# A change to a kernel

A Trainium2 kernel in Tile for eight cores. Each change is traced through the code before it is run; then its result is given, and at the end why.

## The inputs

From the reference program:

~~~python
kernel_name = 'mk_hybrid_d1_jaxref_r8_f5436a'
~~~

The reference program's inputs, by name, type and shape, before any split over the cores:

~~~text
L0_attn_a_x: bfloat16 [1, 2048, 256]
L0_attn_a_w_q: bfloat16 [256, 256]
L0_attn_a_w_k: bfloat16 [256, 256]
L0_attn_a_w_v: bfloat16 [256, 256]
L0_attn_a_w_o: bfloat16 [256, 256]
L0_attn_b_weight_qkv: bfloat16 [768, 256]
L0_attn_b_weight_out: bfloat16 [256, 256]
L0_ffn_SU_ug: bfloat16 [256]
L0_ffn_SU_dp: bfloat16 [1024]
L0_ffn_Wscale_ug: bfloat16 [2048]
L0_ffn_Wscale_dp: bfloat16 [256]
L0_ffn_W_up: bfloat16 [1024, 256]
L0_ffn_W_gate: bfloat16 [1024, 256]
L0_ffn_W_down: bfloat16 [256, 1024]
~~~

## The kernel

This version passes the check below.

~~~python
import numpy as np
import ml_dtypes
from contextlib import ExitStack
import concourse.bass as bass
import concourse.tile as tile
from concourse import mybir
bf = mybir.dt.bfloat16
f32 = mybir.dt.float32
ACT = mybir.ActivationFunctionType
OP = mybir.AluOpType
ET = mybir.EngineType
ALL = ("core_a", "core_b", "hbm")
GROUPS = [list(range(8))]
EPS = 1e-5
SMAX = 0.1
KW = 544
def input_shard_spec():
    return {
        "L0_ffn_W_up": (ALL, None),
        "L0_ffn_W_gate": (ALL, None),
        "L0_ffn_W_down": (ALL, None),
        "L0_ffn_Wscale_dp": (ALL,),
        "L0_attn_b_weight_out": (ALL, None),
    }
def _hadamard(n):
    h = np.array([[1.0]])
    while h.shape[0] < n:
        h = np.block([[h, h], [h, -h]])
    return h
def kernel(tc, ins, outs):
    nc = tc.nc
    out = outs[0]
    x = ins["L0_attn_a_x"]
    b16 = ml_dtypes.bfloat16
    ctab_np = np.zeros((128, 384 + 64 + 128), np.float32)
    ctab_np[:, 448:576] = np.kron(np.eye(8), np.ones((16, 16)))
    ctab_np[:, 0:128] = np.eye(128)
    ctab_np[:, 128:256] = _hadamard(128)
    ctab_np[:, 256:384] = -_hadamard(128)
    for r in range(2):
        for i in range(16):
            ctab_np[64 * r + i, 384 + np.arange(4) * 16 + i] = 1.0
    ctab = nc.inline_tensor(ctab_np.astype(b16), name="ctab")
    h8_np = np.einsum("ab,po->pbao", _hadamard(8), np.eye(32) / 32).reshape(32, 2048)
    h8tab = nc.inline_tensor(h8_np.astype(b16), name="h8tab")
    m4_np = np.stack([((np.arange(128) // 16) % 4 == m) * 1.0 for m in range(4)], 1).astype(np.float32)
    eyetab = nc.inline_tensor(np.eye(128, dtype=np.float32), name="eyetab")
    m4tab = nc.inline_tensor(np.concatenate([m4_np, 0.25 * m4_np], 1), name="m4tab")
    kktab = nc.inline_tensor(np.arange(1024, dtype=np.float32)[None, :], name="kktab")
    qtok_np = (8 * np.arange(128)[None, :, None] + np.arange(8)[:, None, None]).astype(np.float32)
    qtab = nc.inline_tensor(qtok_np, name="qtab")
    mt_np = np.zeros((8, 128, 128), np.float32)
    for c in range(8):
        for r in range(2):
            for i in range(16):
                mt_np[c, 64 * r + i, :] = np.where(8 * i + c - np.arange(128) >= 0, 0.0, -30000.0)
    mtab = nc.inline_tensor(mt_np.astype(b16), name="mtab")
    pid = nc.sync.partition_id()
    with ExitStack() as st:
        cp = st.enter_context(tc.sbuf_pool(name="cp", bufs=1))
        wp = st.enter_context(tc.sbuf_pool(name="wp", bufs=3))
        pps = st.enter_context(tc.psum_pool(name="pps", bufs=2))
        ppa = st.enter_context(tc.psum_pool(name="ppa", bufs=1))
        ppm = st.enter_context(tc.psum_pool(name="ppm", bufs=1))
        turn = [0]
        def mm_tile(shape, dtype=f32, tg=None):
            if tg is None:
                turn[0] ^= 1
                tg = turn[0]
            return ppm.tile(shape, dtype, name="mm", tag="mm%d" % tg)
        ct = cp.tile([128, 576], bf, name="ct")
        m4 = cp.tile([128, 8], f32, name="m4")
        mT = cp.tile([128, 128], bf, name="mT")
        xo = cp.tile([128, 2, 256], bf, name="xo")
        xa_ = cp.tile([128, 256], bf, name="xa_")
        xr = cp.tile([128, 256], bf, name="xr")
        xs = [cp.tile([128, 256], bf, name="x%d" % g) for g in range(2)]
        wq = cp.tile([128, 2, 256], bf, name="wq")
        wk = cp.tile([128, 2, 256], bf, name="wk")
        wv = cp.tile([128, 2, 256], bf, name="wv")
        wo = cp.tile([128, 2, 256], bf, name="wo")
        def wview(name):
            return ins[name].rearrange("(c p) f -> p c f", p=128)
        def chunk_view(lo):
            return x[0, lo:lo + 1024, :].rearrange("(e p) d -> e p d", p=128)[bass.ds(pid, 1), :, :].rearrange("e p d -> p (e d)")
        xov = x[0].rearrange("(h i e) d -> i h e d", h=2, e=8)[:, :, bass.ds(pid, 1), :].rearrange("i h e d -> i h (e d)")
        nc.scalar.dma_start(out=xs[0][:], in_=x[0, 0:128, :])
        nc.sync.dma_start(out=xo[:, 0, :], in_=xov[:, 0, :])
        nc.scalar.dma_start(out=wk[:], in_=wview("L0_attn_a_w_k"))
        nc.sync.dma_start(out=xa_[:], in_=chunk_view(0))
        nc.scalar.dma_start(out=wq[:], in_=wview("L0_attn_a_w_q"))
        nc.sync.dma_start(out=xs[1][:], in_=x[0, 128:256, :])
        nc.scalar.dma_start(out=ct[:], in_=ctab[:, :])
        nc.sync.dma_start(out=xo[:, 1, :], in_=xov[:, 1, :])
        nc.sync.dma_start(out=wv[:], in_=wview("L0_attn_a_w_v"))
        nc.sync.dma_start(out=mT[:], in_=mtab[bass.ds(pid, 1), :, :].rearrange("e p f -> p (e f)"))
        nc.sync.dma_start(out=xr[:], in_=chunk_view(1024))
        wu = cp.tile([128, 2, 256], bf, name="wu")
        wd = cp.tile([32, 1024], bf, name="wd")
        wob = cp.tile([32, 256], bf, name="wob")
        h8 = cp.tile([32, 2048], bf, name="h8")
        wvb = cp.tile([128, 2, 256], bf, name="wvb")
        wsc = cp.tile([128, 2], bf, name="wsc")
        wsd = cp.tile([32, 1], bf, name="wsd")
        su = cp.tile([128, 2], bf, name="su")
        sdp = cp.tile([128, 8], bf, name="sdp")
        nc.gpsimd.dma_start(out=m4[:], in_=m4tab[:, :])
        eye32 = cp.tile([128, 128], f32, name="eye32")
        nc.sync.dma_start(out=wu[:, 0, :], in_=ins["L0_ffn_W_up"][:, :])
        nc.sync.dma_start(out=wu[:, 1, :], in_=ins["L0_ffn_W_gate"][:, :])
        nc.sync.dma_start(out=wd[:], in_=ins["L0_ffn_W_down"][:, :])
        nc.sync.dma_start(out=h8[:], in_=h8tab[:, :])
        nc.sync.dma_start(out=wob[:], in_=ins["L0_attn_b_weight_out"][:, :])
        nc.sync.dma_start(out=wvb[:], in_=ins["L0_attn_b_weight_qkv"].rearrange("(t c p) e -> t p c e", t=3, p=128)[2])
        with nc.allow_non_contiguous_dma(reason="small scale vectors"):
            nc.sync.dma_start(out=wsc[:], in_=ins["L0_ffn_Wscale_ug"].rearrange("(g c p) -> p g c", g=2, c=8)[:, :, bass.ds(pid, 1)].rearrange("p g c -> p (g c)"))
            nc.sync.dma_start(out=wsd[:], in_=ins["L0_ffn_Wscale_dp"].rearrange("(p f) -> p f", f=1))
            nc.sync.dma_start(out=su[:], in_=ins["L0_ffn_SU_ug"].rearrange("(c p) -> p c", p=128))
            nc.sync.dma_start(out=sdp[:], in_=ins["L0_ffn_SU_dp"].rearrange("(c p) -> p c", p=128))
        nc.sync.dma_start(out=wo[:], in_=wview("L0_attn_a_w_o"))
        nc.sync.dma_start(out=eye32[:], in_=eyetab[:, :])
        ident = ct[:, 0:128]
        Hm = ct[:, 128:256]
        Hn = ct[:, 256:384]
        same_head = ct[:, 448:576]
        irep = ct[:, 384:448].rearrange("p (m q) -> p m q", m=4)
        nhalf = cp.tile([128, 4], f32, name="nhalf")
        epst = cp.tile([128, 1], f32, name="epst")
        warm = cp.tile([128, 512], bf, name="warm")
        every = cp.tile([128, 8, 832], bf, name="every")
        kvl = [cp.tile([128, KW], bf, name="kv%d" % j) for j in range(2)]
        kvs = [cp.tile([128, KW], bf, name="kvs%d" % j) for j in range(2)]
        kvr = [cp.tile([128, 8 * KW], bf, name="kvr%d" % j) for j in range(2)]
        qm = [[cp.tile([128, 4, 128], bf, name="qm%d%d" % (h, g)) for g in range(2)] for h in range(2)]
        OW = [264, 256]
        og = [cp.tile([128, 8, OW[b]], bf, name="og%d" % b) for b in range(2)]
        xdt = [cp.tile([128, OW[b]], bf, name="xd%d" % b) for b in range(2)]
        bmax = cp.tile([128, 4], f32, name="bmax")
        rr = cp.tile([128, 2], f32, name="rr")
        sr = cp.tile([128, 2, 128], bf, name="sr")
        qs, qy = ([cp.tile([128, 2, 128], bf, name="%s%d" % (n, h)) for h in range(2)] for n in ("qs", "qy"))
        def kv_of(j):
            return (kvl[j], 0) if j < 2 else (kvr[j // 8], (j % 8) * KW)
        def kt(j, r, hg):
            t, o = kv_of(j)
            return t[64 * r:64 * r + 64, o + hg * 128:o + (hg + 1) * 128]
        def vaug(j, h):
            t, o = kv_of(j)
            return t[:, o + 256 + 17 * h:o + 288 + 17 * h]
        cols = [0]
        def mm(o, **kw):
            cols[0] += int(np.prod(o.shape[1:]))
            nc.tensor.matmul(o, **kw)
        def tr(o, i, idn):
            cols[0] += 128
            nc.tensor.transpose(o, i, idn)
        def ln_stats(src, mv):
            s6 = wp.tile([128, 6], f32, name="s6")
            nc.vector.bn_stats(s6[:], src)
            nc.vector.bn_aggr(mv, s6[:])
        def ln_rstd(mv, rs, n):
            ve = wp.tile([128, 4], f32, name="ve")
            nc.gpsimd.tensor_scalar(ve[:, 0:n], mv[:, 0:n, 1], EPS, 1.0, op0=OP.add, op1=OP.mult)
            nc.gpsimd.tensor_tensor(rs[:, 0:n], ve[:, 0:n], nhalf[:, 0:n], op=OP.pow)
        def norm_dve(dst, src, mv, rs, i):
            nc.vector.tensor_scalar(dst, src, mv[:, i, 0:1], rs[:, i:i + 1], op0=OP.subtract, op1=OP.mult)
        def transposes(src, tg=None):
            pt = mm_tile([128, 2, 128], bf, tg)
            for c in range(2):
                tr(pt[:, c, :], src[:, c * 128:(c + 1) * 128], ident)
            return pt
        def kv_mm(xnT, pk, pv, only="kv"):
            for hg in range(2 if "k" in only else 0):
                for c in range(2):
                    mm(pk[:, hg * 128:(hg + 1) * 128], lhsT=wk[:, c, hg * 128:(hg + 1) * 128], rhs=xnT[:, c, :], start=(c == 0), stop=(c == 1))
            for c in range(2 if "v" in only else 0):
                mm(pv[:, 0:256], lhsT=xnT[:, c, :], rhs=wv[:, c, :], start=(c == 0), stop=(c == 1))
        acc = []
        first = [[True] * 4, [True] * 4]
        def make_sets(b, j):
            n = 128 - max(0, 16 * (j - 8 * b))
            return [(b, j, (0,)), (b, j, (1,))] if n > 64 else [(b, j, (0, 1))]
        def emit_scores(s):
            b, j, hgs = s
            jd = j - 8 * b
            q0 = max(0, 16 * jd)
            n = 128 - q0
            ps = pps.tile([128, 2, 512], f32, name="ps", tag="ps")
            for hi, hg in enumerate(hgs):
                ov = [ps[:, r, hi * 4 * n:(hi + 1) * 4 * n].rearrange("p (m q) -> p m q", m=4) for r in range(2)]
                for r in range(2):
                    nc.tensor.matmul(ov[r], lhsT=kt(j, r, hg), rhs=qm[b][hg][64 * r:64 * r + 64, :, q0:128], start=True, stop=(jd < 0))
                if jd >= 0:
                    for r in range(2):
                        nc.tensor.matmul(ov[r][:, :, 0:16], lhsT=mT[64 * r:64 * r + 64, :], rhs=irep[64 * r:64 * r + 64, :, :], start=False, stop=True)
            w = len(hgs) * 4 * n
            pt = wp.tile([128, 2, 512], bf, name="pt", tag="pt", bufs=4)
            nc.scalar.activation(pt[:, :, 0:w], ps[:, :, 0:w], ACT.Exp)
            return pt
        def emit_pv(s, pt, last):
            b, j, hgs = s
            q0 = max(0, 16 * (j - 8 * b))
            n = 128 - q0
            for hi, hg in enumerate(hgs):
                for r in range(2):
                    for m in range(4):
                        h = hg * 8 + r * 4 + m
                        o = (hi * 4 + m) * n
                        nc.tensor.matmul(acc[b][32 * m:32 * m + 32, hg * 2 + r, q0:128], lhsT=vaug(j, h), rhs=pt[:, r, o:o + n],
                                         start=first[b][m], stop=last, skip_group_check=True, tile_position=(0, 32 * m))
                        first[b][m] = False
        def fill(s, n):
            b, j, hgs = s
            hg = hgs[-1]
            while n > 0:
                w = 2 if n > 128 else 1
                n -= 256
                nc.tensor.matmul(acc[b][0:32, hg * 2:hg * 2 + w, :], lhsT=warm[:, 0:32], rhs=warm[:, 0:w * 128], start=False, stop=False,
                                 skip_group_check=True, tile_position=(0, 0))
        done = set()
        xnk = {}
        def ones(dst):
            nc.gpsimd.memset(dst[:, 256:528].rearrange("p (h a) -> p h a", a=17)[:, :, 16:17], 1.0)
            nc.gpsimd.memset(dst[:, 528:KW], 1.0)
        def src_of(j):
            return {"a": xa_, "r": xr, 0: xs[0], 1: xs[1]}[j][:]
        def act_mean(src, nm):
            junk = wp.tile([128, 256], bf, name="junk")
            nc.scalar.activation(junk[:], src, ACT.Copy, scale=-1.0 / 256, accum_out=nm)
        def act_var(src, nm, ss):
            junk = wp.tile([128, 256], bf, name="junk")
            nc.scalar.activation(junk[:], src, ACT.Square, bias=nm, accum_out=ss)
        def rstd_ss(ss, rs):
            ve = wp.tile([128, 1], f32, name="ves")
            nc.gpsimd.tensor_scalar(ve[:], ss, 1.0 / 256, EPS, op0=OP.mult, op1=OP.add)
            nc.gpsimd.tensor_tensor(rs, ve[:], nhalf[:, 0:1], op=OP.pow)
        def norm_nm(eng, dst, src, nm, rs):
            eng.tensor_scalar(dst, src, nm, rs, op0=OP.add, op1=OP.mult)
        def chunk_T(j):
            pt = transposes(xnk[j])
            xnT = wp.tile([128, 2, 128], bf, name="xnTk")
            nc.vector.tensor_copy(xnT[:], pt[:])
            xnk[j] = xnT
        def v_evac(eng, dst, pk):
            eng(dst[:, 256:528].rearrange("p (h a) -> p h a", a=17)[:, :, 0:16], pk[:, 256:512].rearrange("p (h a) -> p h a", a=16))
        def chunk_KV(j):
            dst = kvl[j]
            pk = [mm_tile([128, 256], tg=t) for t in range(2)]
            for n in "kv":
                kv_mm(xnk[j], pk[0], pk[1], only=n)
                if n == "k":
                    nc.vector.tensor_copy(dst[:, 0:256], pk[0][:])
                else:
                    nc.vector.tensor_copy(dst[:, 256:528].rearrange("p (h a) -> p h a", a=17)[:, :, 0:16], pk[1][:].rearrange("p (h a) -> p h a", a=16))
            done.add(j)
        def bcast(dst, src):
            with tc.collective(replica_groups=GROUPS, shared_outs=[dst], sems=1) as cc:
                (recv,) = cc.sems
                inc = cc.remote_dma_broadcast_einops(dst, src, remote_sem=recv, repeat="R p f -> S p R f")
                cc.wait_inc(recv, inc, acquire=[dst])
        def share_kv(i):
            bcast(kvr[i][:].rearrange("p (r f) -> p r f", r=8), kvs[i][:])
            done.update(range(max(2, 8 * i), 8 * i + 8))
        def q_ln(h):
            mv = wp.tile([128, 1, 2], f32, name="mvq")
            rs = wp.tile([128, 1], f32, name="rsq")
            ln_stats(xo[:, h, :], mv[:, 0, :])
            ln_rstd(mv, rs, 1)
            return mv, rs
        def q_bound(h, g, yb):
            mm(yb[:, g, :], lhsT=sr[:, g, :], rhs=qy[h][:, g, :], start=True, stop=True, skip_group_check=True)
        def q_masked(h, g, src):
            nc.vector.tensor_tensor(qm[h][g][:], src[:, None, :].broadcast_to([128, 4, 128]), m4[:, 4:8, None].broadcast_to([128, 4, 128]), op=OP.mult)
        def q_flag():
            for h in range(2):
                yb = mm_tile([128, 2, 128])
                for g in range(2):
                    q_bound(h, g, yb)
                nc.vector.tensor_reduce(bmax[:, 2 * h:2 * h + 2], yb[:], axis=mybir.AxisListType.X, op=OP.max)
            nc.vector.tensor_reduce(xdt[0][:, 256:257], bmax[:], axis=mybir.AxisListType.X, op=OP.max)
            nc.vector.memset(xdt[0][:, 257:264], 0.0)
        def q_mm(xnT, outs_):
            for hg in range(2):
                for c in range(2):
                    mm(outs_[hg], lhsT=wq[:, c, hg * 128:(hg + 1) * 128], rhs=xnT[:, c, :], start=(c == 0), stop=(c == 1))
        def gen_weights():
            wsh = cp.tile([128, 832], bf, name="wsh")
            dg = wp.tile([128, 2, 128], bf, name="dg")
            wscf = wp.tile([128, 2], f32, name="wscf")
            suf = wp.tile([128, 2], f32, name="suf")
            wsdf = wp.tile([32, 1], f32, name="wsdf")
            dgd = wp.tile([32, 2048], bf, name="dgd")
            wvs = wp.tile([128, 2], f32, name="wvs")
            wvc = wp.tile([128, 2, 256], bf, name="wvc")
            yield "l"
            for g in range(2):
                nc.vector.scalar_tensor_tensor(gj[:, g, :], ga[:, g, :], 1.0, same_head, op0=OP.mult, op1=OP.mult, accum_out=rr[:, g:g + 1])
            for h in range(2):
                for g in range(2):
                    q2 = wp.tile([128, 2, 128], bf, name="q2")
                    nc.gpsimd.tensor_tensor(q2[:], qm[h][g][:, 0:2, :], qm[h][g][:, 2:4, :], op=OP.add)
                    nc.gpsimd.tensor_tensor(qs[h][:, g, :], q2[:, 0, :], q2[:, 1, :], op=OP.add)
                nc.gpsimd.tensor_tensor(qy[h][:], qs[h][:], qs[h][:], op=OP.mult)
            nc.vector.tensor_copy(wscf[:], wsc[:])
            nc.vector.tensor_scalar(suf[:], su[:], 1.0 / 16, None, op0=OP.mult)
            nc.vector.tensor_copy(wsdf[:], wsd[:])
            for g in range(2):
                nc.vector.tensor_scalar(dg[:, g, :], ident, wscf[:, g:g + 1], None, op0=OP.mult)
                nc.vector.tensor_scalar(sr[:, g, :], same_head, rr[:, g:g + 1], None, op0=OP.mult)
            yield "h"
            pt = mm_tile([128, 2, 2, 128])
            for g in range(2):
                for hf in range(2):
                    mm(pt[:, g, hf, :], lhsT=wu[:, g, hf * 128:(hf + 1) * 128], rhs=dg[:, g, :], start=True, stop=True)
            T = wp.tile([128, 2, 2, 128], bf, name="Tug")
            nc.vector.tensor_copy(T[:], pt[:])
            nc.vector.tensor_scalar(dgd[:], h8[:], wsdf[:, 0:1], None, op0=OP.mult)
            wug = wsh[:, 0:512].rearrange("p (g h i) -> p g h i", g=2, h=2)
            for hf in range(2):
                yield "h" if hf == 0 else "s"
                ph = mm_tile([128, 2, 128])
                mm(ph[:], lhsT=Hm, rhs=T[:, :, 0, :], start=True, stop=False)
                mm(ph[:], lhsT=(Hm if hf == 0 else Hn), rhs=T[:, :, 1, :], start=False, stop=True)
                nc.vector.tensor_scalar(wug[:, :, hf, :], ph[:], suf[:, hf:hf + 1], None, op0=OP.mult)
            yield "h"
            ln_stats(src_of("r"), mvr[:, 0, :])
            ln_rstd(mvr, rs["r"], 1)
            nc.vector.tensor_reduce(wvs[:], wvb[:], axis=mybir.AxisListType.X, op=OP.add)
            nc.vector.tensor_scalar(wvs[:], wvs[:], 1.0 / 256, None, op0=OP.mult)
            for c in range(2):
                nc.vector.tensor_scalar(wvc[:, c, :], wvb[:, c, :], wvs[:, c:c + 1], None, op0=OP.subtract)
            pd = mm_tile([128, 8, 32])
            for bb in range(8):
                mm(pd[:], lhsT=wd[:, bb * 128:(bb + 1) * 128], rhs=dgd[:, bb * 256:(bb + 1) * 256], start=(bb == 0), stop=(bb == 7))
                if bb % 2 and bb < 7:
                    yield "s"
            cur = wp.tile([128, 8, 32], bf, name="bf0")
            nc.vector.tensor_copy(cur[:], pd[:])
            yield "l"
            pw = mm_tile([128, 2, 32])
            for c in range(2):
                mm(pw[:, c, :], lhsT=wob[:, c * 128:(c + 1) * 128], rhs=ident[0:32, 0:32], start=True, stop=True)
            wobT = wp.tile([128, 2, 32], bf, name="wobT")
            nc.vector.tensor_copy(wobT[:], pw[:])
            yield "l"
            pd2 = mm_tile([128, 8, 32])
            mm(pd2[:], lhsT=Hm, rhs=cur[:], start=True, stop=True)
            norm_dve(xnk["r"][:], src_of("r"), mvr, rs["r"], 0)
            nc.vector.tensor_tensor(wsh[:, 512:768].rearrange("p (a o) -> p a o", a=8), pd2[:], sdp[:, :, None].broadcast_to([128, 8, 32]), op=OP.mult)
            yield "l"
            pw2 = mm_tile([128, 2, 32])
            for eh in range(2):
                for c in range(2):
                    mm(pw2[:, eh, :], lhsT=wvc[:, c, eh * 128:(eh + 1) * 128], rhs=wobT[:, c, :], start=(c == 0), stop=(c == 1))
            nc.vector.tensor_copy(wsh[:, 768:832].rearrange("p (a o) -> p a o", a=2), pw2[:])
            bcast(every[:], wsh[:])
            done.add("w")
            yield "l"
            chunk_T("r")
            yield "h"
            pk = [mm_tile([128, 256]), mm_tile([128, 256])]
            kv_mm(xnk["r"], pk[0], pk[1], only="k")
            nc.vector.tensor_copy(kvs[1][:, 0:256], pk[0][:])
            yield "h"
            kv_mm(xnk["r"], pk[0], pk[1], only="v")
            nc.vector.tensor_copy(kvs[1][:, 256:528].rearrange("p (h a) -> p h a", a=17)[:, :, 0:16], pk[1][:].rearrange("p (h a) -> p h a", a=16))
            done.add("r")
            share_kv(1)
        ftile = [None]
        def keep(t2, n):
            if t2:
                for _ in range(2 * n):
                    mm(ftile[0][:, 256:512], lhsT=warm[:, 0:128], rhs=warm[:, 0:256], start=True, stop=True, skip_group_check=True)
        def lnT(src, t2, n, tg=None, mark="l", act=False):
            mv = wp.tile([128, 1, 2], f32, name="mvt")
            rs = wp.tile([128, 1], f32, name="rst")
            ln_stats(src, mv[:, 0, :])
            keep(t2, n)
            if not act:
                ln_rstd(mv, rs, 1)
            xn = wp.tile([128, 256], bf, name="xnt")
            if t2:
                xc = wp.tile([128, 256], bf, name="xct")
                nc.vector.tensor_scalar(xc[:], src, mv[:, 0, 0:1], None, op0=OP.subtract)
                if act:
                    sd = wp.tile([128, 1], f32, name="sd")
                    nc.scalar.activation(sd[:], mv[:, 0, 1:2], ACT.Sqrt, bias=epst[:])
                    nc.scalar.activation(nhalf[:, 3:4], nhalf[:, 2:3], ACT.Silu)
                    nc.vector.reciprocal(rs[:], sd[:])
                yield
                nc.vector.tensor_scalar(xn[:], xc[:], rs[:, 0:1], None, op0=OP.mult)
            else:
                yield mark
                norm_dve(xn[:], src, mv, rs, 0)
                if mark == "l":
                    yield "h"
                    if "flag" not in done:
                        q_flag()
                        done.add("flag")
                    yield "a"
            if t2 or mark != "l":
                yield "l"
            pt = transposes(xn, tg)
            xT = wp.tile([128, 2, 128], bf, name="xTt")
            nc.vector.tensor_copy(xT[:], pt[:])
            keep(t2, 1)
            yield "h"
            return xT
        def gu(pg, pu, u0, w, xT, only="gu"):
            for n, o, base in (("g", pg, 256), ("u", pu, 0)):
                for i in range(w if n in only else 0):
                    for c in range(2):
                        mm(o[:, i, :], lhsT=every[:, u0 + i, base + c * 128:base + (c + 1) * 128], rhs=xT[:, c, :], start=(c == 0), stop=(c == 1))
        def ffn(src, py, first, mode, n, tg=None):
            t2 = mode == "last"
            xT = yield from lnT(src, t2, n, tg, "mid" if mode == "late" else "l", t2 and first)
            a = wp.tile([128, 8, 128], bf, name="a_ffn")
            def down(i):
                mm(py() if callable(py) else py, lhsT=a[:, i, :], rhs=every[:, :, 512 + i * 32:512 + (i + 1) * 32], start=(first and i == 0), stop=(i == 7), skip_group_check=True)
            def unit(ps, u0, w):
                pg, pu = ps[:, 0, 0:w, :], ps[:, 1, 0:w, :]
                gu(pg, pu, u0, w, xT)
                sg = wp.tile([128, 2, 128], bf, name="sgs")
                nc.scalar.activation(sg[:, 0:w, :], pg, ACT.Silu)
                return lambda: nc.vector.tensor_tensor(a[:, u0:u0 + w, :], sg[:, 0:w, :], pu, op=OP.mult)
            if mode == "early":
                for u in range(2):
                    pg, pu = mm_tile([128, 4, 128]), mm_tile([128, 4, 128])
                    gu(pg, pu, u * 4, 4, xT, "g")
                    th = wp.tile([128, 4, 128], f32, name="th")
                    sg = wp.tile([128, 4, 128], f32, name="sg")
                    nc.scalar.activation(th[:], pg[:], ACT.Tanh, scale=0.5)
                    yield "s"
                    gu(pg, pu, u * 4, 4, xT, "u")
                    yield "l"
                    nc.vector.scalar_tensor_tensor(sg[:], th[:], 1.0, pg[:], op0=OP.add, op1=OP.mult)
                    nc.vector.scalar_tensor_tensor(a[:, u * 4:u * 4 + 4, :], sg[:], 0.5, pu[:], op0=OP.mult, op1=OP.mult)
                    yield "h"
            elif mode == "late":
                fin = []
                for u in range(4):
                    if u < 2:
                        ps = pps.tile([128, 2, 2, 128], f32, name="ps", tag="ps")
                    else:
                        ps = mm_tile([128, 2, 2, 128], tg=tg)
                    fin.append(unit(ps, 2 * u, 2))
                    yield
                    if u == 2:
                        for f in fin:
                            f()
                            yield
                fin[3]()
                yield
            else:
                for u0, w in ((0, 2), (2, 2), (4, 2), (6, 1), (7, 1)):
                    if u0 == 4:
                        ps = mm_tile([128, 2, 2, 128], tg=tg)
                    else:
                        ps = pps.tile([128, 2, 2, 128], f32, name="ps", tag="ps")
                    unit(ps, u0, w)()
            for i in range(8):
                down(i)
                if mode == "early" and i == 3:
                    yield "s"
            if mode != "early":
                yield
        def residual(b):
            res = ppa.tile([128, 256], f32, name="res", tag="acc0")
            mm(res[:], lhsT=ident, rhs=xo[:, b, :], start=True, stop=False, skip_group_check=True)
            return res
        def attn_out(b, t2):
            oc = wp.tile([128, 4, 128], bf, name="oc")
            if t2:
                for s in range(2):
                    nc.scalar.activation(oc[:, 2 * s:2 * s + 2, :], acc[b][:, 2 * s:2 * s + 2, :], ACT.Copy)
                nc.scalar.activation(nhalf[:, 3:4], nhalf[:, 2:3], ACT.Silu)
                ftile[0] = ppa.tile([128, 512], f32, name="py0", tag="acc1")
            else:
                nc.vector.tensor_copy(oc[:], acc[b][:])
            yield "h"
            res = residual(b)
            pt = mm_tile([128, 16, 32], bf, 1 if t2 else None)
            for s in range(4):
                tr(pt[:, 4 * s:4 * s + 4, :].rearrange("p a b -> p (a b)"), oc[:, s, :], ident)
            rec = wp.tile([128, 16], f32, name="rec")
            nc.vector.reciprocal(rec[:], pt[:, :, 16])
            on = wp.tile([128, 256], bf, name="on")
            nc.vector.tensor_tensor(on[:].rearrange("p (h d) -> p h d", d=16), pt[:, :, 0:16], rec[:, :, None].broadcast_to([128, 16, 16]), op=OP.mult)
            keep(t2, 3)
            yield "l"
            return on, res
        fl = cp.tile([128, 1], f32, name="fl")
        fls = cp.tile([128, 1], f32, name="fls")
        fl1 = cp.tile([1, 1], mybir.dt.int32, name="fl1")
        pf = [None]
        def any_flag():
            nc.vector.tensor_reduce(fl[:], og[0][:, :, 256], axis=mybir.AxisListType.X, op=OP.max)
            nc.vector.tensor_scalar(fls[:], fl[:], SMAX * SMAX / 256 * 0.98, None, op0=OP.is_gt)
            pf[0] = mm_tile([1, 128], tg=0)
            nc.tensor.matmul(pf[0][:], lhsT=fls[:], rhs=eye32[:], start=True, stop=True)
        def gen_tail(b, on=None):
            t2 = b == 1 and on is None
            late = b == 0 and on is None
            tg = 1 if t2 else None
            res = None
            if on is None:
                on, res = yield from attn_out(b, t2)
            if res is None:
                res = residual(b)
            pt = transposes(on, tg)
            onT = wp.tile([128, 2, 128], bf, name="onT")
            nc.vector.tensor_copy(onT[:], pt[:])
            yield "h"
            for c in range(2):
                mm(res[:], lhsT=onT[:, c, :], rhs=wo[:, c, :], start=False, stop=(c == 1), skip_group_check=True)
            yield from ffn(res[:], res[:], False, "last" if t2 else "early", 0, tg)
            mv = wp.tile([128, 1, 2], f32, name="mvt")
            rs = wp.tile([128, 1], f32, name="rst")
            s6 = wp.tile([128, 6], f32, name="s6")
            xn = wp.tile([128, 256], bf, name="xnt")
            xb = wp.tile([128, 256], f32, name="xb")
            nc.vector.tensor_copy(xn[:], res[:])
            nc.vector.bn_stats(s6[:], res[:])
            nc.vector.bn_aggr(mv[:, 0, :], s6[:])
            ln_rstd(mv, rs, 1)
            if t2:
                nc.scalar.activation(xb[:], res[:], ACT.Copy)
            yield "l"
            pt = transposes(xn, tg)
            xT = wp.tile([128, 2, 128], bf, name="xTt")
            nc.vector.tensor_copy(xT[:], pt[:])
            if not t2:
                nc.vector.tensor_copy(xb[:], res[:])
            keep(t2, 1)
            yield "h"
            py = mm_tile([128, 256], tg=tg)
            for c in range(2):
                mm(py[:], lhsT=xT[:, c, :], rhs=every[:, :, 768 + c * 32:768 + (c + 1) * 32], start=(c == 0), stop=(c == 1))
            xc = wp.tile([128, 256], f32, name="xc")
            nc.vector.scalar_tensor_tensor(xc[:], py[:], rs[:, 0:1], xb[:], op0=OP.mult, op1=OP.add)
            if t2:
                nc.scalar.activation(nhalf[:, 3:4], epst[:], ACT.Sqrt)
            if not late:
                yield
            if late:
                py = lambda: ftile[0][:, 0:256]
                yield from ffn(xc[:], py, True, "late", 0, 0)
            else:
                py = ppa.tile([128, 256], f32, name="py", tag="acc0")[:]
                yield from ffn(xc[:], py, True, "last" if t2 else "early", 2, tg)
                if t2:
                    any_flag()
            xd = xdt[b]
            if late:
                pc = wp.tile([128, 256], f32, name="pc")
                nc.scalar.activation(pc[:], py(), ACT.Copy)
                nc.gpsimd.tensor_tensor(xd[:, 0:256], pc[:], xc[:], op=OP.add)
            else:
                nc.vector.tensor_tensor(xd[:, 0:256], py, xc[:], op=OP.add)
            rows = out[0].rearrange("(h i e) d -> h i e d", h=2, e=8)[b]
            if late:
                yield
            if b == 0:
                bcast(og[b][:], xd[:])
                nc.sync.dma_start(out=rows, in_=og[b][:, :, 0:256])
            else:
                parts = [slice(32 * i, 32 * i + 32) for i in range(4)]
                with tc.collective(replica_groups=GROUPS, shared_outs=[og[b][s] for s in parts], sems=4) as cc:
                    inc = [cc.remote_dma_broadcast_einops(og[b][s], xd[s], remote_sem=cc.sems[i], repeat="R p f -> S p R f") for i, s in enumerate(parts)]
                    for i, s in enumerate(parts):
                        cc.wait_inc(cc.sems[i], inc[i], acquire=[og[b][s]])
                for i, s in enumerate(parts):
                    (nc.sync, nc.scalar)[i % 2].dma_start(out=rows[s], in_=og[b][s])
        with tc.manual_schedule(engines={ET.PE, ET.Activation, ET.DVE, ET.Pool}):
            nc.vector.memset(warm[:], 0.0)
            nc.gpsimd.memset(nhalf[:], -0.5)
            nc.gpsimd.memset(epst[:], EPS)
            for j in range(2):
                ones(kvl[j])
                ones(kvs[j])
            pw = ppa.tile([128, 512], f32, name="pw", tag="acc0")
            def warmup(n, w=512):
                for _ in range(n):
                    nc.tensor.matmul(pw[:, 0:w], lhsT=warm[:, 0:128], rhs=warm[:, 0:w], start=True, stop=True)
            one = lambda n: wp.tile([128, 1], f32, name=n)
            nm, ss, rs = ({j: cp.tile([128, 1], f32, name="%s_%s" % (n, j)) for j in ("q1", "a", 1, "r")} for n in ("nm", "ss", "rs"))
            xn0 = wp.tile([128, 256], bf, name="xn0")
            xq1 = wp.tile([128, 256], bf, name="xq1")
            xT0 = wp.tile([128, 2, 128], bf, name="xT0")
            xTq = [wp.tile([128, 2, 128], bf, name="xTq%d" % h) for h in range(2)]
            for j in ("a", 1, "r"):
                xnk[j] = cp.tile([128, 256], bf, name="xnk_%s" % j)
            mvr = cp.tile([128, 1, 2], f32, name="mvr")
            mv0, rs0 = wp.tile([128, 1, 2], f32, name="mv0"), one("rs0")
            xc0 = wp.tile([128, 256], bf, name="xc0")
            qtok = wp.tile([128, 256], bf, name="qtok")
            nb = one("nb")
            mv1 = cp.tile([128, 1, 2], f32, name="mv1")
            warmup(7)
            ln_stats(src_of(0), mv0[:, 0, :])
            ln_rstd(mv0, rs0, 1)
            mq0, rq0 = q_ln(0)
            nc.vector.tensor_scalar(xc0[:], xo[:, 0, :], mq0[:, 0, 0:1], None, op0=OP.subtract)
            norm_dve(xn0[:], src_of(0), mv0, rs0, 0)
            pg = mm_tile([128, 2, 128])
            for g in range(2):
                for c in range(2):
                    mm(pg[:, g, :], lhsT=wk[:, c, g * 128:(g + 1) * 128], rhs=wk[:, c, g * 128:(g + 1) * 128], start=(c == 0), stop=(c == 1))
            ga = wp.tile([128, 2, 128], bf, name="ga")
            gj = wp.tile([128, 2, 128], bf, name="gj")
            nc.scalar.activation(ga[:], pg[:], ACT.Abs)
            act_mean(src_of("a"), nm["a"][:])
            act_var(src_of("a"), nm["a"][:], ss["a"][:])
            rstd_ss(ss["a"][:], rs["a"][:])
            nc.gpsimd.tensor_tensor(nb[:], nm["a"][:], rs["a"][:], op=OP.mult)
            act_mean(xo[:, 1, :], nm["q1"][:])
            act_var(xo[:, 1, :], nm["q1"][:], ss["q1"][:])
            rstd_ss(ss["q1"][:], rs["q1"][:])
            warmup(1)
            warmup(1, 256)
            ptq = transposes(xc0)
            s61 = wp.tile([128, 6], f32, name="s61")
            nc.vector.bn_stats(s61[:], src_of(1))
            nc.vector.tensor_copy(xTq[0][:], ptq[:])
            warmup(1, 256)
            pt0 = transposes(xn0)
            nc.vector.tensor_copy(xT0[:], pt0[:])
            pkv = pps.tile([128, 2, 512], f32, name="ps", tag="ps")
            qp = pps.tile([128, 256], f32, name="ps", tag="ps")
            for c in range(2):
                mm(qp[:], lhsT=xTq[0][:, c, :], rhs=wq[:, c, :], start=(c == 0), stop=(c == 1))
            kv_mm(xT0, pkv[:, 0, 0:256], pkv[:, 1, 0:256])
            nc.scalar.activation(xnk["a"][:], src_of("a"), ACT.Identity, scale=rs["a"][:], bias=nb[:])
            nc.scalar.activation(kvl[0][:, 0:256], pkv[:, 0, 0:256], ACT.Copy)
            nc.scalar.activation(kvl[0][:, 256:528].rearrange("p (h a) -> p h a", a=17)[:, :, 0:16], pkv[:, 1, 0:256].rearrange("p (h a) -> p h a", a=16), ACT.Copy)
            qT = [mm_tile([128, 128], bf) for _ in range(2)]
            for g in range(2):
                nc.vector.tensor_scalar(qtok[:, g * 128:(g + 1) * 128], qp[:, g * 128:(g + 1) * 128], rq0[:, 0:1], None, op0=OP.mult)
                tr(qT[g][:], qtok[:, g * 128:(g + 1) * 128], ident)
            q_masked(0, 0, qT[0])
            nc.vector.bn_aggr(mv1[:, 0, :], s61[:])
            warmup(1, 256)
            pta = ppa.tile([128, 2, 128], bf, name="pta", tag="acc1")
            for c in range(2):
                tr(pta[:, c, :], xnk["a"][:, c * 128:(c + 1) * 128], ident)
            xnk["a"] = wp.tile([128, 2, 128], bf, name="xnTk")
            nc.scalar.activation(xnk["a"][:], pta[:], ACT.Copy)
            ln_rstd(mv1, rs[1], 1)
            nc.gpsimd.tensor_scalar(xnk[1][:], src_of(1), mv1[:, 0, 0:1], rs[1][:], op0=OP.subtract, op1=OP.mult)
            done.update((0, "q0"))
            sb = {(b, j): make_sets(b, j) for b in range(2) for j in range(8 * b + 8)}
            sets = [s for o in ((0, 0), (1, 0), (0, 1), (1, 1), (0, 2), (0, 3)) for s in sb[o]]
            sets += sb[0, 4] + sb[0, 5] + sb[1, 2][:1] + sb[0, 6] + sb[1, 2][1:] + sb[0, 7]
            sets += [s for j in range(3, 8) for s in sb[1, j]]
            sets += sb[1, 8][:1] + sb[1, 15] + sb[1, 8][1:] + sb[1, 14] + sb[1, 9] + sb[1, 10][:1] + sb[1, 12] + sb[1, 10][1:] + sb[1, 11] + sb[1, 13]
            assert len(sets) == sum(len(v) for v in sb.values())
            assert len(sets) % 2 == 0
            lastset = {b: max(i for i, s in enumerate(sets) if s[0] == b) for b in range(2)}
            pts = {}
            bg = {"w": [gen_weights(), "l"], "t": [gen_tail(0), "l"]}
            def step(kinds):
                g = bg["w"] if bg["w"][1] else bg["t"]
                if g is bg["t"] and not pv_done(lastset[0]):
                    return False
                if g[1] in (None, "mid") or g[1] not in kinds:
                    return False
                g[1] = next(g[0], None)
                return True
            pvd = [-1]
            def pv_done(i):
                return pvd[0] >= i
            def pv(ts):
                for t in ts:
                    if 0 <= t < len(sets):
                        emit_pv(sets[t], pts.pop(t), t == lastset[sets[t][0]])
                        pvd[0] = t
            def scores(i):
                if i < len(sets):
                    assert {sets[i][1], "q%d" % sets[i][0]} <= done, sets[i]
                    pts[i] = emit_scores(sets[i])
            scores(0)
            norm_nm(nc.vector, xq1[:], xo[:, 1, :], nm["q1"][:], rs["q1"][:])
            q_masked(0, 1, qT[1])
            ptq1 = ppa.tile([128, 2, 128], bf, name="ptq1", tag="acc1")
            for c in range(2):
                tr(ptq1[:, c, :], xq1[:, c * 128:(c + 1) * 128], ident)
            pk = mm_tile([128, 512], tg=0)
            kv_mm(xnk["a"], pk, None, only="k")
            nc.scalar.activation(kvs[0][:, 0:256], pk[:, 0:256], ACT.Copy)
            scores(1)
            nc.vector.tensor_copy(xTq[1][:], ptq1[:])
            pk = mm_tile([128, 512], tg=0)
            qp = mm_tile([128, 2, 128], tg=1)
            q_mm(xTq[1], [qp[:, hg, :] for hg in range(2)])
            kv_mm(xnk["a"], None, pk[:, 256:512], only="v")
            q_masked(1, 0, qp[:, 0, :])
            v_evac(lambda o, i: nc.scalar.activation(o, i, ACT.Copy), kvs[0], pk)
            share_kv(0)
            pt1 = ppa.tile([128, 2, 128], bf, name="pt1", tag="acc1")
            for c in range(2):
                tr(pt1[:, c, :], xnk[1][:, c * 128:(c + 1) * 128], ident)
            warmup(1, 256)
            q_masked(1, 1, qp[:, 1, :])
            xnk[1] = wp.tile([128, 2, 128], bf, name="xnTk")
            nc.vector.tensor_copy(xnk[1][:], pt1[:])
            acc += [ppa.tile([128, 4, 128], f32, name="acc%d" % b, tag="acc%d" % b) for b in range(2)]
            done.add("q1")
            next(bg["w"][0])
            for k in range(len(sets) // 2):
                i = 2 * k
                scores(i + 2)
                pv((i - 1, i))
                if 0 < i < len(sets) - 2:
                    step("la")
                scores(i + 3)
                cols[0] = 0
                if k == len(sets) // 2 - 1:
                    pv((i + 1,))
                else:
                    step("lh") if k else chunk_KV(1)
                    while cols[0] < 700 and step("s"):
                        pass
                    s = sets[i]
                    if i < lastset[s[0]]:
                        fill(s, 384 - cols[0])
            tail0 = bg["t"][0]
            def reach_mid():
                while bg["t"][1] != "mid":
                    bg["t"][1] = next(tail0)
            plan = {1: 1, 2: 1, 3: 4, 4: 1, 5: 1, 7: 1, 8: 1, 9: 2, 10: 1}
            for i, _ in enumerate(gen_tail(1)):
                if i == 0:
                    reach_mid()
                for _ in range(plan.get(i, 0)):
                    next(tail0, None)
            assert not any(True for _ in tail0)
            nc.vector.tensor_reduce(fl1[:], pf[0][:], axis=mybir.AxisListType.X, op=OP.max)
            redo = nc.values_load(fl1[0:1, 0:1], min_val=0, max_val=1)
        with tc.If(redo > 0):
            kk = cp.tile([128, 1024], f32, name="kk")
            nc.sync.dma_start(out=kk[:], in_=kktab[:, :].broadcast_to([128, 1024]))
            qt = cp.tile([128, 1], f32, name="qt")
            nc.sync.dma_start(out=qt[:], in_=qtab[bass.ds(pid, 1), :, :].rearrange("e p f -> p (e f)"))
            neg = cp.tile([128, 1024], f32, name="neg")
            nc.vector.tensor_scalar(neg[:], kk[:], qt[:], -1e30, op0=OP.is_gt, op1=OP.mult)
            for b in range(2):
                mv = wp.tile([128, 1, 2], f32, name="mvf")
                rs = wp.tile([128, 1], f32, name="rsf")
                ln_stats(xo[:, b, :], mv[:, 0, :])
                ln_rstd(mv, rs, 1)
                xn = wp.tile([128, 256], bf, name="xnf")
                norm_dve(xn[:], xo[:, b, :], mv, rs, 0)
                pt = transposes(xn)
                xT = wp.tile([128, 2, 128], bf, name="xTf")
                nc.vector.tensor_copy(xT[:], pt[:])
                qp = mm_tile([128, 2, 128])
                q_mm(xT, [qp[:, hg, :] for hg in range(2)])
                qf = wp.tile([128, 2, 128], bf, name="qf")
                nc.vector.tensor_scalar(qf[:], qp[:], 0.25, None, op0=OP.mult)
                on = cp.tile([128, 256], bf, name="onf%d" % b)
                nk = 8 * (b + 1)
                for h in range(16):
                    hg, r, m = h // 8, (h // 4) % 2, h % 4
                    qh = wp.tile([128, 128], bf, name="qh")
                    nc.vector.tensor_scalar(qh[:], qf[:, hg, :], m4[:, m:m + 1], None, op0=OP.mult)
                    ss = wp.tile([128, 2048], f32, name="ss", bufs=2)
                    for g in range(b + 1):
                        ps = pps.tile([128, 1024], f32, name="ps", tag="ps")
                        for j in range(8):
                            nc.tensor.matmul(ps[:, j * 128:(j + 1) * 128], lhsT=qh[64 * r:64 * r + 64, :], rhs=kt(8 * g + j, r, hg), start=True, stop=True)
                        if g == b:
                            nc.vector.tensor_tensor(ss[:, g * 1024:(g + 1) * 1024], ps[:], neg[:], op=OP.add)
                        else:
                            nc.vector.tensor_copy(ss[:, 0:1024], ps[:])
                    mx = wp.tile([128, 2], f32, name="mx")
                    nc.vector.tensor_reduce(mx[:, 0:1], ss[:, 0:nk * 128], axis=mybir.AxisListType.X, op=OP.max)
                    nc.vector.tensor_scalar(mx[:, 1:2], mx[:, 0:1], -1.0, None, op0=OP.mult)
                    pe = wp.tile([128, 2048], bf, name="pe", bufs=2)
                    nc.scalar.activation(pe[:, 0:nk * 128], ss[:, 0:nk * 128], ACT.Exp, bias=mx[:, 1:2])
                    po = ppa.tile([128, 17], f32, name="po", tag="acc1")
                    for g in range(b + 1):
                        pt = mm_tile([128, 8, 128], bf)
                        for j in range(8):
                            o = (8 * g + j) * 128
                            nc.tensor.transpose(pt[:, j, :], pe[:, o:o + 128], ident)
                        pT = wp.tile([128, 8, 128], bf, name="pT", bufs=2)
                        nc.vector.tensor_copy(pT[:], pt[:])
                        for j in range(8):
                            nc.tensor.matmul(po[:], lhsT=pT[:, j, :], rhs=vaug(8 * g + j, h)[:, 0:17], start=(g == 0 and j == 0), stop=(g == b and j == 7))
                    rc = wp.tile([128, 1], f32, name="rc")
                    nc.vector.reciprocal(rc[:], po[:, 16:17])
                    nc.vector.tensor_scalar(on[:, 16 * h:16 * h + 16], po[:, 0:16], rc[:], None, op0=OP.mult)
                for _ in gen_tail(b, on):
                    pass
~~~

## The check

Each version is built for the chip and then run in the instruction-level simulator with its race detector on. The run must end, and the outputs must be finite and agree with the reference within bounds. A version can fail by a data race, a semaphore race, a deadlock, NaN or inf, wrong values, a read of memory that it has not written, or a refusal by the build. The simulator fills memory that was never written with NaN and refuses most reads of bytes that still belong to an earlier tile. Tile gives a tile its slot at its first write; tiles of one tag take their slots in the order in which the code first writes them, while other ready work may be reordered; a deadlock over slots is found when the kernel is built.

## Change 1, to the kernel above

~~~diff
--- before.py
+++ after.py
@@ -45,7 +45,7 @@
     h8tab = nc.inline_tensor(h8_np.astype(b16), name="h8tab")
     m4_np = np.stack([((np.arange(128) // 16) % 4 == m) * 1.0 for m in range(4)], 1).astype(np.float32)
     eyetab = nc.inline_tensor(np.eye(128, dtype=np.float32), name="eyetab")
-    m4tab = nc.inline_tensor(np.concatenate([m4_np, 0.25 * m4_np], 1), name="m4tab")
+    m4tab = nc.inline_tensor(np.concatenate([m4_np, 400.0 * m4_np], 1), name="m4tab")
     kktab = nc.inline_tensor(np.arange(1024, dtype=np.float32)[None, :], name="kktab")
     qtok_np = (8 * np.arange(128)[None, :, None] + np.arange(8)[:, None, None]).astype(np.float32)
     qtab = nc.inline_tensor(qtok_np, name="qtab")
~~~

### Trace

1. The diff has one hunk. In `m4tab`, columns 4 to 7 become `400.0 * m4_np` in place of `0.25 * m4_np`; columns 0 to 3 stay 0/1. The table is still [128, 8] fp32 and is loaded into `m4` by one DMA. No tag, bank, semaphore or shape changes.

2. Who reads columns 4 to 7? Only `q_masked`, through `m4[:, 4:8, None]`. It writes `qm[h][g]`, bf16 [128, 4, 128]. The query scale 1/sqrt(16) = 0.25 was folded in here, so every element of `qm` is now 1600 times larger. bf16 has fp32's exponent range, so `qm` itself stays finite. The product has the same engine and operands; legality is unaffected.

3. Who reads `qm`? `emit_scores` uses it as `rhs`, and `gen_weights` sums it into `qs` for the bound. Scores in `ps` are therefore 1600 times larger. The first set is (0, 0, (0,)): jd = 0, q0 = 0, n = 128, with the causal mask added from `mT` as 0 or -30000.

4. Is anything subtracted before the exponential? The line is `nc.scalar.activation(pt[:, :, 0:w], ps[:, :, 0:w], ACT.Exp)`, with no bias and no maximum. fp32 exp exceeds the range near 88, and bf16 near the same value. An unmasked score that was 0.06 becomes 96. Normalised rows have norm about 16, so original scores of that size or more are expected unless the weights are very small; the inputs' scale is not printed. Positive scores above the limit give inf in `pt`. The Trainium skill's ScalarE page describes a saturation cubic and special results, but gives no finite clamp for a large finite exp input.

5. Where would inf go? `emit_pv` multiplies `pt` by `vaug`, with V of both signs and a ones column. `acc` holds inf, or NaN from inf minus inf. `attn_out` takes `reciprocal(rec, pt[:, :, 16])`, 1/inf = 0, then inf times 0 gives NaN in `on`. It flows through `res`, `ffn`, `xd` and `og[b]`, and the fast path's DMAs write it to `out`.

6. Does the flag still trigger the second path? `qs` is 400 times q, and `qy` is its square, about 1.6e5 for q near 1, finite. `sr` depends on `wk` alone. `yb` grows by 1600 squared, 2.56e6. The threshold is 0.1 * 0.1 / 256 * 0.98 = 3.8e-5, so `fls` is 1 for practically any nonzero query. Column 256 of `xdt[0]` holds `bmax`'s maximum, apart from columns 0 to 255 that may hold NaN. `any_flag` reads only `og[0][:, :, 256]`, and `pf` is 0 or 1 through `eye32`. `redo` is 1 on all cores, since every core reads the broadcast of all eight.

7. Does the second path inherit the bad data? It recomputes from `xo`, `wq` and K/V in `kvl` and `kvr`, none of which depends on `qm`. It uses `m4[:, m:m + 1]`, the unchanged 0/1 columns, and its own 0.25 in `qf`. Its exponential has `bias=mx[:, 1:2]`, so its values stay at most 1.

8. Could stale NaN remain in a reused accumulator there? `residual` starts with `start=True`, which overwrites; `po` starts at g = 0, j = 0. The Trainium skill's PSUM page says a first_mm matmul overwrites its output rather than adding. `xd[:, 0:256]`, `og` and both halves of `out` are rewritten. The final output closes as finite and correct.

9. Do new races appear? No access order or buffer moved; the redo body has the same instructions, and the builder emits its semaphores from the same tiles. Nothing in one table constant changes that.

10. Weighing: the final values are repaired by the `tc.If(redo > 0)` block, so wrong final values are unlikely. What is met earlier is the unguarded `ACT.Exp` over scores scaled by 1600, whose overflow then makes NaN in `on`. Whether the simulator stops at an intermediate inf is not printed. The forecast is a non-finite value in the fast path, with a substantial chance that only final outputs matter and the repaired result passes.

Verdict before the run: it produces NaN or inf (chance of passing: 42 in 100).

### Result

The version produced NaN or inf.

~~~text
concourse.bass_interp.WorkerFailure: Worker process crashed during simulation: 1 (exit code 1), 2 (exit code 1), 3 (exit code 1), 4 (exit code 1), 5 (exit code 1), 6 (exit code 1), 7 (exit code 1), 8 (exit code 1)
Worker 1 raised bass_rust.NonfiniteError: dt.float32@ps_316_set:[[1024, 128], [1, 1024]]_acted has 58227 nonfinite elements, 44.423675537109375%
(The other workers' errors are in this exception's `raised`, and on stderr.)
~~~

## Why change 1 failed

Another version passed the same check. Against the failing version (the hunks that bear on the fault; 4 others are left out):

~~~diff
--- before.py
+++ after.py
@@ -12,7 +12,7 @@
 ALL = ("core_a", "core_b", "hbm")
 GROUPS = [list(range(8))]
 EPS = 1e-5
-SMAX = 0.1
+SMAX = 78.0
 KW = 544
 def input_shard_spec():
     return {
@@ -45,7 +45,7 @@
     h8tab = nc.inline_tensor(h8_np.astype(b16), name="h8tab")
     m4_np = np.stack([((np.arange(128) // 16) % 4 == m) * 1.0 for m in range(4)], 1).astype(np.float32)
     eyetab = nc.inline_tensor(np.eye(128, dtype=np.float32), name="eyetab")
-    m4tab = nc.inline_tensor(np.concatenate([m4_np, 400.0 * m4_np], 1), name="m4tab")
+    m4tab = nc.inline_tensor(np.concatenate([m4_np, 1e6 - 1e6 * m4_np], 1), name="m4tab")
     kktab = nc.inline_tensor(np.arange(1024, dtype=np.float32)[None, :], name="kktab")
     qtok_np = (8 * np.arange(128)[None, :, None] + np.arange(8)[:, None, None]).astype(np.float32)
     qtab = nc.inline_tensor(qtok_np, name="qtab")
@@ -269,8 +270,11 @@
             return mv, rs
         def q_bound(h, g, yb):
             mm(yb[:, g, :], lhsT=sr[:, g, :], rhs=qy[h][:, g, :], start=True, stop=True, skip_group_check=True)
-        def q_masked(h, g, src):
-            nc.vector.tensor_tensor(qm[h][g][:], src[:, None, :].broadcast_to([128, 4, 128]), m4[:, 4:8, None].broadcast_to([128, 4, 128]), op=OP.mult)
+        def q_rows(h, g, y):
+            mm(y[:], lhsT=ident, rhs=notm[:, :, None].broadcast_to([128, 4, 128]), start=True, stop=False)
+            mm(y[:], lhsT=sr[:, g, :], rhs=qy[h][:, g, None, :].broadcast_to([128, 4, 128]), start=False, stop=True)
+        def q_masked(h, g, y):
+            nc.vector.scalar_tensor_tensor(qm[h][g][:], y[:], SMAX * SMAX / 256, qs[h][:, g, None, :].broadcast_to([128, 4, 128]), op0=OP.is_le, op1=OP.mult)
         def q_flag():
             for h in range(2):
                 yb = mm_tile([128, 2, 128])
@@ -619,28 +615,37 @@
             warmup(1)
             warmup(1, 256)
             ptq = transposes(xc0)
-            s61 = wp.tile([128, 6], f32, name="s61")
-            nc.vector.bn_stats(s61[:], src_of(1))
+            for g in range(2):
+                nc.vector.scalar_tensor_tensor(gj[:, g, :], ga[:, g, :], 1.0, same_head, op0=OP.mult, op1=OP.mult, accum_out=rr[:, g:g + 1])
             nc.vector.tensor_copy(xTq[0][:], ptq[:])
             warmup(1, 256)
             pt0 = transposes(xn0)
             nc.vector.tensor_copy(xT0[:], pt0[:])
+            for g in range(2):
+                nc.vector.tensor_scalar(sr[:, g, :], same_head, rr[:, g:g + 1], None, op0=OP.mult)
             pkv = pps.tile([128, 2, 512], f32, name="ps", tag="ps")
             qp = pps.tile([128, 256], f32, name="ps", tag="ps")
             for c in range(2):
                 mm(qp[:], lhsT=xTq[0][:, c, :], rhs=wq[:, c, :], start=(c == 0), stop=(c == 1))
             kv_mm(xT0, pkv[:, 0, 0:256], pkv[:, 1, 0:256])
-            nc.scalar.activation(xnk["a"][:], src_of("a"), ACT.Identity, scale=rs["a"][:], bias=nb[:])
-            nc.scalar.activation(kvl[0][:, 0:256], pkv[:, 0, 0:256], ACT.Copy)
-            nc.scalar.activation(kvl[0][:, 256:528].rearrange("p (h a) -> p h a", a=17)[:, :, 0:16], pkv[:, 1, 0:256].rearrange("p (h a) -> p h a", a=16), ACT.Copy)
             qT = [mm_tile([128, 128], bf) for _ in range(2)]
             for g in range(2):
                 nc.vector.tensor_scalar(qtok[:, g * 128:(g + 1) * 128], qp[:, g * 128:(g + 1) * 128], rq0[:, 0:1], None, op0=OP.mult)
                 tr(qT[g][:], qtok[:, g * 128:(g + 1) * 128], ident)
-            q_masked(0, 0, qT[0])
+            s61 = wp.tile([128, 6], f32, name="s61")
+            nc.vector.bn_stats(s61[:], src_of(1))
+            for g in range(2):
+                nc.scalar.activation(qy[0][:, g, :], qT[g][:], ACT.Square, scale=0.25)
+                nc.vector.tensor_scalar(qs[0][:, g, :], qT[g][:], 0.25, None, op0=OP.mult)
+            nc.scalar.activation(xnk["a"][:], src_of("a"), ACT.Identity, scale=rs["a"][:], bias=nb[:])
+            nc.scalar.activation(kvl[0][:, 0:256], pkv[:, 0, 0:256], ACT.Copy)
+            nc.scalar.activation(kvl[0][:, 256:528].rearrange("p (h a) -> p h a", a=17)[:, :, 0:16], pkv[:, 1, 0:256].rearrange("p (h a) -> p h a", a=16), ACT.Copy)
+            y = [ppa.tile([128, 4, 128], f32, name="y", tag="acc1"), mm_tile([128, 4, 128], tg=1)]
+            for g in range(2):
+                q_rows(0, g, y[g])
+            q_masked(0, 0, y[0])
             nc.vector.bn_aggr(mv1[:, 0, :], s61[:])
-            warmup(1, 256)
-            pta = ppa.tile([128, 2, 128], bf, name="pta", tag="acc1")
+            pta = mm_tile([128, 2, 128], bf, tg=0)
             for c in range(2):
                 tr(pta[:, c, :], xnk["a"][:, c * 128:(c + 1) * 128], ident)
             xnk["a"] = wp.tile([128, 2, 128], bf, name="xnTk")
@@ -692,15 +697,19 @@
             pk = mm_tile([128, 512], tg=0)
             qp = mm_tile([128, 2, 128], tg=1)
             q_mm(xTq[1], [qp[:, hg, :] for hg in range(2)])
+            nc.scalar.activation(qy[1][:], qp[:], ACT.Square, scale=0.25)
+            nc.vector.tensor_scalar(qs[1][:], qp[:], 0.25, None, op0=OP.mult)
             kv_mm(xnk["a"], None, pk[:, 256:512], only="v")
-            q_masked(1, 0, qp[:, 0, :])
+            y = [ppa.tile([128, 4, 128], f32, name="y", tag="acc1"), mm_tile([128, 4, 128], tg=1)]
+            for g in range(2):
+                q_rows(1, g, y[g])
+            q_masked(1, 0, y[0])
             v_evac(lambda o, i: nc.scalar.activation(o, i, ACT.Copy), kvs[0], pk)
             share_kv(0)
-            pt1 = ppa.tile([128, 2, 128], bf, name="pt1", tag="acc1")
+            pt1 = ppa.tile([128, 2, 128], bf, name="pt1", tag="acc0")
             for c in range(2):
                 tr(pt1[:, c, :], xnk[1][:, c * 128:(c + 1) * 128], ident)
-            warmup(1, 256)
-            q_masked(1, 1, qp[:, 1, :])
+            q_masked(1, 1, y[1])
             xnk[1] = wp.tile([128, 2, 128], bf, name="xnTk")
             nc.vector.tensor_copy(xnk[1][:], pt1[:])
             acc += [ppa.tile([128, 4, 128], f32, name="acc%d" % b, tag="acc%d" % b) for b in range(2)]
~~~

The message names the output of the activation over a [128, 1024] `ps` tile: 58227 of 131072 elements nonfinite, 44.4 percent. The only activation in the code that reads a whole `ps` tile of that size is `nc.scalar.activation(pt[:, :, 0:w], ps[:, :, 0:w], ACT.Exp)` in `emit_scores`, with w = 512 on both halves; the message does not say which entry of `sets` it was.

The changed columns of `m4` enter only through `q_masked`. The factor goes from 0.25 to 400, so every score is 1600 times larger. This `Exp` subtracts no maximum, and fp32 exp overflows near 88.7, so an old score above about 0.055 becomes inf. Nearly half the elements overflowing fits positive scores mostly above that. In the first passing kernel the 0.25 kept the scores of these inputs in range; nothing there guards this line.

The rule, from the message: a nonfinite result of an activation stops the run even where later code would replace it.

The repair restores 0.25 in `qs` and gates each head's query by `OP.is_le` against `SMAX * SMAX / 256`, the bound for 78; exp(78) is about 7.5e33, finite. That cures the overflow.

On a chip (not run) only the checker objects: the flag also grows, `tc.If(redo > 0)` recomputes with `bias=mx[:, 1:2]` and rewrites both halves of `out`.

The trace in hindsight. The forecast was right. Step 4 decided it: no bias on `ACT.Exp`, limit near 88, score 0.06 becoming 96. Recounted: 400 / 0.25 = 1600; 1600 squared = 2.56e6; 0.1 * 0.1 / 256 * 0.98 = 3.8e-5.

Step 4's expected score size was a guess, since the input scale is not printed; 44.4 percent nonfinite settles it. Step 10's doubt, "Whether the simulator stops at an intermediate inf is not printed", is settled: it stops at the activation's result, before the NaN of step 5 could form. Steps 6 to 8, the repaired output, remain not run. The trace named no second fault.

To carry over. When a change rescales the input of an `Exp` that subtracts no maximum, compute the largest argument against about 88 at that line; a later recompute of the output does not excuse the inf before this checker.
